# A change to a kernel

A Trainium2 kernel in Tile. Each change is traced through the code before it is run; then its result is given, and at the end why.

## The reference

~~~python
import numpy as np
import jax
import jax.numpy as jnp
def _softmax(x, axis=-1):
    return jax.nn.softmax(x, axis=axis)
def _gelu(x):
    return jax.nn.gelu(x, approximate=True)
def _silu(x):
    return jax.nn.silu(x)
def _sigmoid(x):
    return jax.nn.sigmoid(x)
def _layernorm(x, axis=-1, eps=1e-05):
    m = jnp.mean(x, axis=axis, keepdims=True)
    v = jnp.var(x, axis=axis, keepdims=True)
    return (x - m) / jnp.sqrt(v + eps)
def _scatter_add(tgt, idx, src, axis=0):
    return tgt.at[idx].add(src)
def _segment_sum(src, seg, n):
    return jax.ops.segment_sum(src, seg, n)
kernel_name = 'mk_gnn_resnorm_d1_gnn_r8_b32963'
def setup_inputs(seed: int=0):
    np.random.seed(seed)
    _w = jnp.asarray
    def _rec_inputs():
        import jax
        import jax.numpy as jnp
        _gk = jax.random.key(seed)
        x = -0.000202 + 1 * jax.random.normal(jax.random.fold_in(_gk, 1), (6250, 128), jnp.float32)
        src = jax.random.randint(jax.random.fold_in(_gk, 2), (100000,), 0, 6250, jnp.int32)
        dst = jax.random.randint(jax.random.fold_in(_gk, 3), (100000,), 0, 6250, jnp.int32)
        _o = jnp.argsort(dst, stable=True)
        src = src[_o]
        dst = dst[_o]
        edge_attr_4 = 0.000714719 + 1.00021 * jax.random.normal(jax.random.fold_in(_gk, 11), (100000, 4), jnp.float32)
        return (x, src, dst, edge_attr_4)
    x, src, dst, edge_attr_4 = _rec_inputs()
    def _L0_gnn_setup():
        import jax, jax.numpy as jnp
        import numpy as np
        N = 6250
        E = 100000
        H = 128
        ED = 4
        def layer_norm(x, g, b, eps=1e-05):
            mu = jnp.mean(x, axis=-1, keepdims=True)
            var = jnp.mean(jnp.square(x - mu), axis=-1, keepdims=True)
            return (x - mu) * jax.lax.rsqrt(var + eps) * g + b
        key = jax.random.key(seed)
        ks = jax.random.split(key, 12)
        def lin(k, fan_in, fan_out):
            bound = 1.0 / np.sqrt(fan_in)
            kw, kb = jax.random.split(k)
            W = jax.random.uniform(kw, (fan_in, fan_out), minval=-bound, maxval=bound, dtype=jnp.float32)
            b = jax.random.uniform(kb, (fan_out,), minval=-bound, maxval=bound, dtype=jnp.float32)
            return (W, b)
        node_features = jax.random.normal(ks[0], (N, H), dtype=jnp.float32)
        edge_index = jax.random.randint(ks[1], (2, E), 0, N, dtype=jnp.int32)
        edge_features = jax.random.normal(ks[2], (E, ED), dtype=jnp.float32)
        mW1, mb1 = lin(ks[3], 2 * H + ED, H)
        mW2, mb2 = lin(ks[4], H, H)
        uW1, ub1 = lin(ks[5], 2 * H, H)
        uW2, ub2 = lin(ks[6], H, H)
        ln_g = jnp.ones((H,), dtype=jnp.float32)
        ln_b = jnp.zeros((H,), dtype=jnp.float32)
        return {'node_features': node_features, 'edge_features': edge_features, 'mW1': mW1, 'mb1': mb1, 'mW2': mW2, 'mb2': mb2, 'uW1': uW1, 'ub1': ub1, 'uW2': uW2, 'ub2': ub2, 'ln_g': ln_g, 'ln_b': ln_b, 'edge_index': edge_index}
    _L0_gnn_all = _L0_gnn_setup()
    _L0_gnn_in = {k: v for k, v in _L0_gnn_all.items() if k in ('mW1', 'mb1', 'mW2', 'mb2', 'uW1', 'ub1', 'uW2', 'ub2', 'ln_g', 'ln_b')}
    del _L0_gnn_all
    return {'x': x, 'src': src, 'dst': dst, 'edge_attr_4': edge_attr_4, 'L0_gnn_mW1': _L0_gnn_in['mW1'], 'L0_gnn_mb1': _L0_gnn_in['mb1'], 'L0_gnn_mW2': _L0_gnn_in['mW2'], 'L0_gnn_mb2': _L0_gnn_in['mb2'], 'L0_gnn_uW1': _L0_gnn_in['uW1'], 'L0_gnn_ub1': _L0_gnn_in['ub1'], 'L0_gnn_uW2': _L0_gnn_in['uW2'], 'L0_gnn_ub2': _L0_gnn_in['ub2'], 'L0_gnn_ln_g': _L0_gnn_in['ln_g'], 'L0_gnn_ln_b': _L0_gnn_in['ln_b']}
def reference(x, src, dst, edge_attr_4, L0_gnn_mW1, L0_gnn_mb1, L0_gnn_mW2, L0_gnn_mb2, L0_gnn_uW1, L0_gnn_ub1, L0_gnn_uW2, L0_gnn_ub2, L0_gnn_ln_g, L0_gnn_ln_b):
    import jax
    import jax.numpy as jnp
    def _L0_gnn_ref(node_features, edge_features, mW1, mb1, mW2, mb2, uW1, ub1, uW2, ub2, ln_g, ln_b, edge_index):
        import jax, jax.numpy as jnp
        import numpy as np
        N = 6250
        E = 100000
        H = 128
        ED = 4
        def layer_norm(x, g, b, eps=1e-05):
            mu = jnp.mean(x, axis=-1, keepdims=True)
            var = jnp.mean(jnp.square(x - mu), axis=-1, keepdims=True)
            return (x - mu) * jax.lax.rsqrt(var + eps) * g + b
        src = edge_index[0]
        dst = edge_index[1]
        msg_in = jnp.concatenate([node_features[src], node_features[dst], edge_features], axis=1)
        h = jax.nn.silu(msg_in @ mW1 + mb1)
        messages = h @ mW2 + mb2
        aggregated = jax.ops.segment_sum(messages, dst, num_segments=N)
        upd_in = jnp.concatenate([node_features, aggregated], axis=1)
        u = jax.nn.silu(upd_in @ uW1 + ub1)
        updated = u @ uW2 + ub2
        return layer_norm(node_features + updated, ln_g, ln_b)
    edge_index = jnp.stack([src, dst])
    x = _layernorm(x + _L0_gnn_ref(x, edge_attr_4, L0_gnn_mW1, L0_gnn_mb1, L0_gnn_mW2, L0_gnn_mb2, L0_gnn_uW1, L0_gnn_ub1, L0_gnn_uW2, L0_gnn_ub2, L0_gnn_ln_g, L0_gnn_ln_b, edge_index), axis=-1)
    return x
~~~

## The kernel

This version passes the check below. Parts that the changes do not touch are left out, as marked.

~~~python
from contextlib import ExitStack
from bisect import bisect_right
from math import ceil, floor, prod, sqrt
import concourse.bass as bass
import concourse.tile as tile
from concourse import mybir
from concourse.masks import make_identity
from concourse._compat import with_exitstack
F32 = mybir.dt.float32
I32 = mybir.dt.int32
F16 = mybir.dt.float16
BF16 = mybir.dt.bfloat16
AF = mybir.ActivationFunctionType
OP = mybir.AluOpType
AX = mybir.AxisListType
ENG = mybir.EngineType
PSUM = bass.MemoryType.PSUM
DRAM = bass.MemoryType.DRAM
P = 128
EPS = 1e-5
IN_RANGE = "indices of nodes, which the reference takes to be in range"
@with_exitstack
def kernel_body(
    ctx: ExitStack,
    tc: tile.TileContext,
    x: bass.AP,
    src: bass.AP,
    dst: bass.AP,
    edge_attr: bass.AP,
    mW1: bass.AP,
    mb1: bass.AP,
    mW2: bass.AP,
    mb2: bass.AP,
    uW1: bass.AP,
    ub1: bass.AP,
    uW2: bass.AP,
    ub2: bass.AP,
    ln_g: bass.AP,
    ln_b: bass.AP,
    out: bass.AP,
):
    nc = tc.nc
    N, H = x.shape
    E, ED = edge_attr.shape
    assert H == P and mW1.shape[0] == 2 * H + ED
    NT = -(-N // P)
    NP = NT * P
    G = 8
    GE = G * P
    NG = -(-E // GE)
    assert NG <= P
    W = 80
    WS = 104
    NW = NP + W
    AW = 704
    K1 = W + ED
    RB = 14
    AHEAD = 4
    LEAD = 3
    PACE = 3.5
    NEAR = 2.5
    RAW = 5
    NM = 4
    NST = 3
    NC = 10
    EC = E // NC
    EQ = 80
    EJ = EC // EQ
    TI = -(-E // P)
    SQ = 112
    SK = NG * G // SQ
    assert NG % RB == 0 and EC * NC == E and EJ * EQ == EC and SQ * SK == NG * G
    BN = 4
    batches = [(BN * k, BN) for k in range(NT // BN - 1)]
    rest_t = NT - BN * len(batches)
    batches += [(NT - rest_t, rest_t - 2), (NT - 2, 2)]
    NB = len(batches)
    last = [G * k + G for k in range(NB - 2)] + [NG - 4, NG - 1]
    assert rest_t == 5 and last[NB - 3] == NG - 10
    Q0, QD, QN = 15, 4, 20
    by_sort = {Q0 + QD * q: q for q in range(QN)}
    listed = [g for g in range(NG) if g not in by_sort]
    GR = 4
    C = GE // GR
# ... lines 85 to 91 stand in the diff
    AC = NT // 4
    LISTS = 3
    assert RS <= P and W <= S0 and S0 + G * ED == P and listed[RAW] == RAW
    def turn_of(g):
        return listed.index(g)
    def stage_of(g):
        return next((j for j, l in enumerate(listed) if l >= g), len(listed))
    def x_stage(k):
        return stage_of(G * k - G - LEAD)
    def made_for(g):
        stage = stage_of(g) - 5 if g in by_sort else turn_of(g) - LEAD
        return max(k for k in range(NB) if k < 2 or x_stage(k) + 2 < stage)
    def ahead(g, n):
        i = listed.index(g) + n
        return listed[i] if i < len(listed) else NG
    def window(b, half):
        def edge(node, sign):
            q = node * GE / N
            return q + sign * (sqrt(16 * max(q - q * q / GE, 0.0) + SLACK) + 1.5)
        lo = max(floor(edge(b * P, -1)), half * HB)
        hi = min(ceil(edge(min(b * P + P - 1, N - 1), 1)) + 1, half * HB + HB)
        return lo, hi
    consts = ctx.enter_context(tc.tile_pool(name="consts", bufs=1))
    dram = ctx.enter_context(tc.tile_pool(name="dram", bufs=1, space=DRAM))
    def groups(n, g):
        return [(i, min(g, n - i)) for i in range(0, n, g)]
    def tiles_of(g):
        return min(G, TI - g * G)
    def batch_of(g):
        return next(k for k in range(NB) if g <= last[k])
    def bcast(name, row):
        t = consts.tile([P, H], F32, name=name)
        nc.sync.dma_start(t, row.rearrange("(o f) -> o f", o=1).to_broadcast([P, H]))
        return t
    work_at, product_at = [0], [None]
    def counted(ins, to, share=1.0):
        work_at.append(work_at[-1] + share * max(P, prod(to.shape[1:])))
        product_at.append(ins)
    def matmul(to, *operands, share=1.0, **flags):
        counted(nc.tensor.matmul(to, *operands, **flags), to, share)
    def transpose(to, *operands):
        counted(nc.tensor.transpose(to, *operands), to)
    edges = ExitStack()
    edges.enter_context(tc.manual_schedule())
    kept = edges.enter_context(tc.tile_pool(name="kept", bufs=1))
    gath = edges.enter_context(tc.tile_pool(name="gath", bufs=AHEAD + 2))
    work = edges.enter_context(tc.tile_pool(name="edge", bufs=2))
    node = edges.enter_context(tc.tile_pool(name="node", bufs=2))
    ps = edges.enter_context(tc.tile_pool(name="edge_ps", bufs=2, space=PSUM))
    ps1 = edges.enter_context(tc.tile_pool(name="one_ps", bufs=1, space=PSUM))
    start = ExitStack()
    first = start.enter_context(tc.tile_pool(name="first", bufs=1, side="right"))
    def wide():
        return ps.tile([P, G, P], F32, name="pre")
    def narrow():
        return ps1.tile([P, 2 * P], F32, name="pt")
    def bank():
        return ps1.tile([P, BN, P], F32, name="pn")
    src_l = first.tile([SQ, SK, P], I32, name="src_l")
    nf_e = E // P
    nc.sync.dma_start(src_l[:, 0, :], src[: SQ * P].rearrange("(p c) -> p c", c=P))
    nf = N // P
    w1 = consts.tile([P, 2, H], F32, name="w1")
    xs, xT = {}, {}
    def load_x(eng, k, pool, **kw):
        i0, n = batches[k]
        xs[k] = pool.tile([P, BN, H], F32, **kw)
        if i0 + n > nf:
            nc.vector.memset(xs[k][:, nf - i0, :], 0.0)
            eng.dma_start(xs[k][: N - nf * P, nf - i0, :], x[nf * P :])
        n = min(n, nf - i0)
        eng.dma_start(
            xs[k][:, :n, :], x[i0 * P : (i0 + n) * P].rearrange("(i p) c -> p i c", p=P)
        )
    def load_first(k):
        eng = nc.sync if k % 2 else nc.scalar
        if k < 2:
            load_x(eng, k, node, name="x", bufs=3)
        else:
            load_x(eng, k, first, name="xf", bufs=NX)
    load_first(0)
    load_first(1)
    nc.scalar.dma_start(w1, mW1[: 2 * H].rearrange("(s k) f -> k s f", k=P))
    NX = 8
# ... lines 176 to 179 left out
    w_row_i = first.tile([P, W], I32, name="w_row_i")
    nc.gpsimd.iota(w_row_i, pattern=[[1, W]], base=0, channel_multiplier=0)
    p_row_i = first.tile([P, G], I32, name="p_row_i")
# ... lines 183 to 185 left out
    src_0 = first.tile([SQ, P], F32, name="src_0")
# ... lines 187 to 210 left out
    floor_i = first.tile([1, NG], I32, name="floor_i")
    ceil_i = first.tile([1, (NB + 1) * G], I32, name="ceil_i")
# ... lines 213 to 218 left out
    pos_i = first.tile([R, C], I32, name="pos_i")
# ... lines 220 to 223 left out
    dst_l = first.tile([P, GE], I32, name="dst_l")
    full, rest = divmod(E, GE)
    low = full // 32 * 32
    if rest:
        nc.vector.memset(dst_l[low:NG], N)
    nc.sync.dma_start(dst_l[:low], dst[: low * GE].rearrange("(p j) -> p j", j=GE))
    for k in range(low, full):
# ... lines 231 to 239 left out
    A = kept.tile([P, NT, H], F32, name="A")
# ... lines 241 to 246 left out
    part_i = first.tile([P, 1], I32, name="part_i")
# ... lines 248 to 272 left out
    apart = first.tile([R, 1], F32, name="apart")
# ... lines 274 to 280 left out
    def lists_1():
        base_c = first.tile([NG, 1], F32, name="base_c")
        nc.vector.tensor_copy(base_c, dst_l[:, 0:1])
        rel_t = first.tile([P, GE], F32, name="rel_n")
# ... lines 285 to 291 left out
        for g in range(NG):
            k = made_for(g)
            usual = (g + G // 2) // G
            if k < usual and g >= G:
                nc.vector.memset(
                    ceil_i[:, g + G // 2 : g + G // 2 + 1],
                    sum(n for _, n in batches[: k + 1]) * P - W,
                )
    def lists_2():
# ... lines 301 to 311 left out
        base_f = first.tile([1, NG], F32, name="base_f")
        nc.vector.tensor_copy(base_f, to_row(parts["base_c"], NG))
        parts["base_f"] = base_f
    def lists_3():
# ... lines 316 to 319 left out
        off = first.tile([1, NG], F32, name="off")
# ... lines 321 to 323 left out
        lim = first.tile([1, NG], F32, name="lim")
# ... lines 325 to 327 left out
    def rest_of_sources():
        src_n = parts["src_n"] = first.tile([SQ, SK, P], F32, name="src_n")
# ... lines 330 to 337 left out
    def check_1():
        parts["far"] = first.tile([NG, 2], F32, name="far")
# ... lines 340 to 346 left out
    def check_3():
        off, lim = parts["off"], parts["lim"]
        worst = parts["worst"] = first.tile([1, 5], F32, name="worst")
# ... lines 350 to 363 left out
    turn = edges.enter_context(tc.tile_pool(name="turn", bufs=1))
# ... lines 365 to 370 left out
    def attribute_rows(c):
        t = turn.tile([EQ, ED, EJ], F32, name="ea_t")
        nc.scalar.copy(t, ea_l.pop(c).rearrange("q (j d) -> q d j", d=ED))
# ... lines 374 to 386 left out
    def turned_x(k, pt, pool, **kw):
# ... lines 388 to 391 left out
        nc.scalar.copy(xT[k][:, : n * P], pt[:, :n, :].rearrange("p i f -> p (i f)"))
# ... lines 393 to 405 left out
    def make_a(k, pm):
        i0, n = batches[k]
        product(k, 0, pm)
        nc.vector.tensor_copy(A[:, i0 : i0 + n], pm[:, :n])
        nc.sync.dma_start(by_node(tab_a)[:, i0 : i0 + n, :], A[:, i0 : i0 + n])
    def turned_first(k):
        pt = wide()
        if k < 2:
            turned_x(k, pt, node, name="xT", bufs=3)
        else:
            turned_x(k, pt, first, name="xT", bufs=2)
# ... lines 417 to 440 left out
    def fill_ends():
        zeros = first.tile([W, H], F32, name="zeros")
        nc.vector.memset(zeros, 0.0)
        nc.sync.dma_start(tab_b[NP:NW], zeros)
        pad = first.tile([ED, NG * GE - E], F32, name="pad")
# ... lines 446 to 469 left out
    def merged():
        pt = narrow()
        transpose(pt[:, :H], w2, ident)
        w2t = first.tile([P, H], F32, name="w2t")
        nc.scalar.copy(w2t, pt[:, :H])
        pw = narrow()
        matmul(pw[:, :H], w2t, u1[:, 1, :], start=True, stop=True)
        nc.scalar.copy(wc, pw[:, :H])
        pb = narrow()
        matmul(pb[0:1, :H], mb2_col, u1[:, 1, :], start=True, stop=True)
        nc.scalar.copy(bc_row, pb[0:1, :H])
# ... lines 481 to 495 left out
    def load_bases(g):
        for to, of, eng, top in ((bases, base_i, ENG.SP, NP), (offs, off_i, ENG.DVE, AW - W)):
            _, vals = nc.values_load_multi_w_load_instructions(
# ... lines 499 to 535 left out
    def turned_rows(g):
# ... lines 537 to 540 left out
        xg[g] = first.tile([P, G, P], F32, name="xg", bufs=2)
        nc.scalar.copy(xg[g], px)
# ... lines 543 to 587 left out
    def open_batch(k):
# ... lines 589 to 591 left out
        if k:
            width = batches[k - 1][1] * P
            c0 = AW - width
            nc.scalar.copy(acc[k][:, :c0], acc[k - 1][:, width:])
            nc.scalar.copy(deg[k][:, :c0], deg[k - 1][:, width:])
        nc.scalar.copy(acc[k][:, c0:], zero.to_broadcast([P, AW - c0]))
        nc.scalar.copy(deg[k][:, c0:], zero[0:1].to_broadcast([1, AW - c0]))
# ... lines 599 to 627 left out
    def node_u(k):
# ... lines 629 to 635 left out
        uT[k] = node.tile([P, BN, P], F32, name="uT", bufs=1)
        nc.scalar.activation(uT[k][:, :n].rearrange("p i f -> p (i f)"), p, AF.Silu, bias=ub1_col)
    def node_y(k):
        n = batches[k][1]
        u = uT.pop(k)
        py = bank()
# ... lines 642 to 644 left out
        y_sb[k] = node.tile([P, BN, H], F32, name="y", bufs=1)
# ... lines 646 to 655 left out
    def inverse(lo, hi, k=None):
        r = node.tile([P, 2, 2 * BN], F32, name="r")
        nc.scalar.activation(r[:, 0, lo:hi], var[:, lo:hi, 1], AF.Sqrt, bias=eps)
        if k is not None:
# ... lines 660 to 664 left out
        nc.vector.reciprocal(r[:, 0, lo:hi], r[:, 0, lo:hi])
        if hi > BN:
            nc.vector.scalar_tensor_tensor(
                r[:, 1, BN:hi], var[:, BN:hi, 0], -1.0, r[:, 0, BN:hi], op0=OP.mult, op1=OP.mult
            )
        return r
    def scaled(to, v, r, lo, n):
        for i in range(n):
            nc.scalar.activation(
# ... lines 674 to 676 left out
                bias=r[:, 1, lo + i : lo + i + 1],
                scale=r[:, 0, lo + i : lo + i + 1],
# ... lines 679 to 697 left out
    def node_stage(j):
# ... lines 699 to 709 left out
        for k in range(2, NB):
            if j == x_stage(k):
                load_x(nc.sync, k, node, name="x", bufs=3)
            if j == x_stage(k) + 1:
                turned_x(k, bank(), node, name="xT", bufs=3)
            if j == x_stage(k) + 2:
                make_b(k)
    def turned_lists():
        pt = selected()
        for f, of in enumerate((src_i, rel)):
            picked = first.tile([P, QN, G], F32, name="picked")
            nc.vector.tensor_copy(picked, of[:, Q0 : Q0 + QN * QD : QD, :])
# ... lines 722 to 729 left out
    def sort_steps():
# ... lines 731 to 734 left out
        sign = first.tile([R, 2 * LR - 1], F32, name="sign")
        keys = first.tile([R, 2, C], F32, name="keys")
# ... lines 737 to 742 left out
        def make():
# ... lines 744 to 749 left out
            bit = first.tile([R, LR], I32, name="bit")
# ... lines 751 to 760 left out
                rel_i, rel_i, P - 1, pos_i, op0=OP.bitwise_and, op1=OP.bitwise_or
            )
            nc.vector.scalar_tensor_tensor(
                natural.bitcast(I32), src_q, 18, rel_i,
                op0=OP.logical_shift_left, op1=OP.bitwise_or,
            )
            nc.vector.tensor_copy(keys[:, 0], natural)
        at = [0]
        def stage(d, turn, last):
            of = keys[:, at[0]]
            at[0] = 1 - at[0]
            to = natural if last else keys[:, at[0]]
            for u, op in ((0, OP.min), (1, OP.max)):
                nc.vector.tensor_tensor(cut(to, d, u), cut(of, d, 0), cut(of, d, 1, turn), op=op)
        def signed(s):
            nc.vector.tensor_scalar(natural, natural, sign[:, s : s + 1], None, op0=OP.mult)
        def across(x, turn):
            other = rel_q
            nc.vector.stream_shuffle(whole_q, whole, [p ^ x for p in range(32)])
            nc.vector.scalar_tensor_tensor(
                natural, other[:, ::-1] if turn else other, -1.0, natural, op0=OP.mult, op1=OP.max
            )
        def plain():
            nc.vector.tensor_scalar(keys[:, at[0]], natural, sign[:, 0:1], None, op0=OP.mult)
        todo = [make]
        for level in range(1, 11):
            if level > LC:
                x = (1 << (level - LC)) - 1
                plan = [(x, True, level - LC - 1)]
                plan += [(1 << k, False, k) for k in range(level - LC - 2, -1, -1)]
                s = None
                for x, turn, k in plan:
                    todo.append(lambda c=k if s is None else LR + k: signed(c))
                    s = k
                    todo.append(lambda x=x, turn=turn: across(x, turn))
                todo.append(plain)
            top = min(level, LC) - 1
            for d in range(top, -1, -1):
                turn = level <= LC and d == top and d > 0
                last = level >= LC and d == 0
                todo.append(lambda d=d, turn=turn, last=last: stage(d, turn, last))
        def spread():
            k = natural.bitcast(I32)
            U = dst_t[:R, : 4 * C].rearrange("r (f c) -> r f c", f=4)
            for f, (by, mask) in enumerate(((18, GE - 1), (10, P - 1), (7, G - 1), (0, P - 1))):
                nc.vector.tensor_scalar(
                    U[:, f, :], k, by, mask, op0=OP.logical_shift_right, op1=OP.bitwise_and
                )
            V = parts["rel_t"][:R].bitcast(F16)[:, : 4 * C].rearrange("r (f c) -> r f c", f=4)
            nc.vector.tensor_copy(V, U)
            nc.sync.dma_start(sd.rearrange("f (p c) -> p f c", c=C), V)
            nc.vector.tensor_copy(rel_q, U[:, 3])
        def turned_back():
            pt = narrow()
            for u in range(GT):
                transpose(pt[:, u * R : (u + 1) * R], rel_q[:, u * P : (u + 1) * P], ident[:R, :R])
            nc.vector.tensor_copy(
                rel_s.rearrange("c q (r u) -> c u (q r)", u=GT),
                pt[:, : GT * R].rearrange("c (u k) -> c u k", u=GT),
            )
        def distance():
            nc.vector.tensor_scalar(
                node_i, natural.bitcast(I32), 18, None, op0=OP.logical_shift_right
            )
            q = keys[:, 0]
            nc.vector.tensor_scalar(
                q, node_i, -float(GE), GE / N, op0=OP.add, op1=OP.mult
            )
            d = natural
            nc.vector.scalar_tensor_tensor(
                d, pos_i, -1.0 / P, q, op0=OP.mult, op1=OP.add
            )
            nc.vector.tensor_mul(d, d, d)
            s = rel_i.bitcast(F32)
            nc.vector.tensor_scalar(s, q, 16.0 / GE, -16.0, op0=OP.mult, op1=OP.add)
            nc.vector.tensor_mul(s, s, q)
            nc.vector.tensor_add(d, d, s)
            nc.vector.tensor_reduce(apart, d, AX.X, OP.max)
        return todo + [check_1, check_2, spread, distance, check_3, check_4], turned_back
    sel = []
    def prepare():
        pool = edges.enter_context(tc.tile_pool(name="sel", bufs=1, side="right"))
        t = {
            "O": lambda: pool.tile([P, G // 2, HB], BF16, name="O", bufs=3),
            "sc": lambda: pool.tile([P, 2, GE], F16, name="sc", bufs=2),
            "ar": lambda: pool.tile([P, GE], F16, name="ar"),
            "h": lambda: pool.tile([P, G, H], F32, name="h_s"),
            "hT": lambda: pool.tile([P, HB], F32, name="hT", bufs=2),
        }
        t["Oc"] = pool.tile([P, GE], F32, name="Oc")
        t["st"] = pool.tile([P, GE], F32, name="st_s")
        t["mv"] = [pool.tile([P, H], F32, name=f"mv_s{k}") for k in range(2)]
        t["at"] = pool.tile([P, P], F32, name="at_s")
        nc.vector.memset(t["st"][S0 - 32 : S0], 0.0)
        for m in t["mv"]:
            nc.vector.memset(m[S0 - 32 : S0], 0.0)
        nc.vector.memset(t["at"][:, :S0], 0.0)
        t["low"] = pool.tile([P, NT, H], BF16, name="A_low")
        t["first"] = pool.tile([P, AC + 1, 2, H], BF16, name="A_high")
        for i in range(G):
            for m in t["mv"]:
                nc.sync.dma_start(m[S0 + ED * i : S0 + ED * i + ED], mW1[2 * H :])
        sel.append(t)
    now = {}
    A_16 = A.rearrange("p i f -> p (i f)").bitcast(BF16).rearrange("p (i s f) -> p i s f", s=2, f=H)
    def parts_of(b):
        t = sel[0]
        upper = t["first"][:, b] if b < AC + 1 else A_16[:, b - AC - 1]
        return upper[:, 0], upper[:, 1], t["low"][:, b]
    def piece(c):
        b0 = c * AC + min(c, 1)
        n = AC if c else AC + 1
        upper = sel[0]["first"] if c == 0 else A_16[:, b0 - AC - 1 : b0 - 1]
        return A[:, b0 : b0 + n], upper, sel[0]["low"][:, b0 : b0 + n]
    def split_high(c):
        a, upper, _ = piece(c)
        nc.scalar.copy(upper[:, :, 0], a)
    def split_middle(c):
        a, upper, _ = piece(c)
        nc.vector.tensor_sub(a, a, upper[:, :, 0])
        nc.scalar.copy(upper[:, :, 1], a)
    def split_low(c):
        a, upper, low = piece(c)
        nc.vector.tensor_sub(low, a, upper[:, :, 1])
    def load_sorted(g):
        t, q = sel[0], by_sort[g]
        cols = slice(q * GE, (q + 1) * GE)
        need_bases(g)
        now["sc", g] = t["sc"]()
        nc.sync.dma_start(
            now["sc", g], sd[0:2, cols].rearrange("(o f) e -> o f e", o=1).to_broadcast([P, 2, GE])
        )
        now["ar"] = t["ar"]()
        nc.sync.dma_start(now["ar"][:W], sd[3:4, cols].to_broadcast([W, GE]))
        nc.sync.dma_start(now["ar"][S0:], sd[2:3, cols].to_broadcast([P - S0, GE]))
        nc.sync.dma_start(
            t["at"][:, S0:],
            edge_attr[g * GE : (g + 1) * GE].rearrange("(c a) d -> c (a d)", a=G),
        )
        nc.sync.dma_start(t["mv"][q % 2][:W], tab_b[bass.ds(bases[g], W), :])
    def sorted_matrices(g):
        t = sel[0]
        nc.vector.tensor_scalar(
            t["st"][:W],
            now["ar"][:W],
            p_col[:W],
            0.0,
            op0=OP.is_equal,
            op1=OP.add,
            accum_out=deg_col(g),
        )
        nc.vector.tensor_scalar(t["Oc"], now["sc", g][:, 1], p_col, None, op0=OP.is_equal)
    def picks(g, c):
        half, r0 = c // 2, c % 2 * (G // 2)
        O = sel[0]["O"]()
        key = now["sc", g][:, 0, half * HB : (half + 1) * HB]
        for j in range(G // 2):
            r = r0 + j
            if j < 2:
                nc.vector.tensor_scalar(
                    O[:, j], key, p_rows[:, r : r + 1], None, op0=OP.is_equal
                )
            else:
                nc.scalar.activation(O[:, j], key, AF.Square, bias=p_less[:, r : r + 1])
        nc.scalar.activation(O[:, 2:], O[:, 2:], AF.Relu, bias=ones[:, 0:1], scale=-1.0)
        now[c] = O
    def selected():
        return ps1.tile([P, HB], F32, name="po")
    def attribute_part(half):
        t = sel[0]
        cols = slice(half * HB, (half + 1) * HB)
        px = bank().rearrange("p i f -> p (i f)")
        matmul(px, t["at"], t["Oc"][:, cols], start=True, stop=True)
        nc.vector.scalar_tensor_tensor(
            t["st"][S0:, cols], now["ar"][S0:, cols], part[S0:], px[S0:],
            op0=OP.is_equal, op1=OP.mult,
        )
    def begin_half(g, half):
        t = sel[0]
        now["po"] = selected()
        matmul(
            now["po"], t["mv"][by_sort[g] % 2], t["st"][:, half * HB : (half + 1) * HB], start=True, stop=False
        )
    def select(c):
        half, r0 = c // 2, c % 2 * (G // 2)
        O, po = now.pop(c), now["po"]
        todo = []
        for b in range(NT):
            if r0 <= b % G < r0 + G // 2:
                lo, hi = window(b, half)
                if lo < hi:
                    todo.append((b, lo - half * HB, hi - half * HB))
        for i, (b, lo, hi) in enumerate(todo):
            for a in parts_of(b):
                last_one = c % 2 == 1 and i == len(todo) - 1 and a.tensor is sel[0]["low"].tensor
                matmul(
                    po[:, lo:hi], a, O[:, b % G - r0, lo:hi],
                    start=False, stop=last_one, share=1 / 3,
                )
    def sorted_hidden(half):
        now["hT", half] = sel[0]["hT"]()
        nc.scalar.activation(now["hT", half], now.pop("po"), AF.Silu)
    def turned_hidden(g, half):
        if half == 0:
            h_s[g] = sel[0]["h"]()
        px = bank().rearrange("p i f -> p (i f)")
        hT = now.pop(("hT", half))
        for i in range(G // 2):
            transpose(px[:, i * P : (i + 1) * P], hT[:, i * P : (i + 1) * P], ident)
        nc.scalar.copy(
            h_s[g][:, half * G // 2 : (half + 1) * G // 2].rearrange("p i f -> p (i f)"), px
        )
    def sorted_oh(g):
        oh[g] = ohbuf[NST]
        nc.vector.tensor_tensor(
            oh[g][:, :, :W],
            w_row[:, None, :].to_broadcast([P, G, W]),
            rel_s[:, by_sort[g], :, None].to_broadcast([P, G, W]),
            op=OP.is_equal,
        )
    def sorted_ahead(j):
        for k in by_sort:
            if j == stage_of(k) - 5:
                load_sorted(k)
    def sorted_first(j):
        for k in by_sort:
            if stage_of(k) == j:
                turned_hidden(k, 1)
    def sorted_before(j):
        for k in by_sort:
            if stage_of(k) == j:
                add(k, sums(k))
        for k in by_sort:
            d = stage_of(k) - j
            if d == 4:
                attribute_part(0)
            if d == 3:
                begin_half(k, 0)
                select(0)
                select(1)
                sorted_hidden(0)
            if d == 2:
                turned_hidden(k, 0)
                begin_half(k, 1)
                select(2)
            if d == 1:
                select(3)
                sorted_hidden(1)
                sorted_oh(k)
    def sorted_behind(j):
        for k in by_sort:
            d = stage_of(k) - j
            if d == 4:
                attribute_part(1)
        for k in by_sort:
            d = stage_of(k) - j
            if d == 5:
                sorted_matrices(k)
            if d in (5, 4, 3, 2):
                picks(k, 5 - d)
    def tables():
        steps = []
        def b_first(k):
            make_b(k)
            destinations(k)
        stages = [lists_1, lists_2, lists_3, rest_of_sources]
        stages += [lambda k=k: b_first(k) for k in range(2)]
        pt = {0: turned_first(0)}
        for k in range(NB):
            if k + 1 < NB:
                pt[k + 1] = turned_first(k + 1)
                if 2 + NX <= k + 1 + NX < NB:
                    load_first(k + 1 + NX)
            make_a(k, pt.pop(k)[:, BN:])
            for step in fills[2 * k : 2 * k + 2]:
                step()
            if k == 4:
                attributes(0)
            if k == 6:
                attribute_rows(0)
            if k >= LISTS and k - LISTS < len(stages):
                stages[k - LISTS]()
            elif k >= LISTS:
                if not steps:
                    steps, turned_back = sort_steps()
                for step in steps[:3]:
                    step()
                steps = steps[3:]
        return steps, turned_back
    todo, turned_back = tables()
    tables_end = work_at[-1]
    open_batch(0)
    for g in range(2):
        load(g)
        matrices(g)
    load(2)
    for g in range(2):
        turned_rows(g)
    before_rows(0)
    hidden(0)
    for j, g in enumerate(listed):
        begun[g] = work_at[-1]
        if g == 2:
            weights()
        if g == 5:
            merged()
        if g == SORTED:
# ... lines 1068 to 1074 stand in the diff
            at = stage_of(max(1, c * EC // GE - 9))
            if j == at:
                attributes(c)
            if j == at + 1:
                attribute_rows(c)
        sorted_ahead(j)
        sorted_first(j)
        if g + AHEAD >= RAW:
            fetch(ahead(g, AHEAD))
        if g + 2 < RAW:
            turned_rows(g + 2)
        load(ahead(g, LEAD))
        matrices(ahead(g, 2))
        for c in pieces:
            split_middle(c)
        if g < SORTED:
            n = -(-len(todo) // (SORTED - g))
            for step in todo[:n]:
                step()
            todo = todo[n:]
        if g == last[NB - 2] + 1:
            node_y(NB - 2)
        before_rows(ahead(g, 1))
        if g == last[NB - 2] + 1:
            r = inverse(0, 2 * BN, NB - 2)
            node_z(NB - 2, r)
            node_o(NB - 3, r)
        hidden(ahead(g, 1))
        if g == NG - 1:
            with_b(NB - 1)
            node_x(NB - 1)
        sorted_before(j)
        for c in pieces:
            split_low(c)
        add(g, sums(g))
        sorted_behind(j)
        node_stage(j)
        if g == last[NB - 2]:
            node_u(NB - 2)
    k = NB - 1
    n = batches[k][1]
    node_u(k)
    junk = node.tile([P, 1], F32, name="junk", bufs=1)
    nc.scalar.activation(junk, eps, AF.Sqrt)
    node_y(k)
    r = inverse(0, BN + batches[k - 1][1], k)
    node_z(k, r)
    node_o(k - 1, r)
    node_o(k, inverse(BN, BN + n))
    knots = [g for g in listed if g <= Q0 + 1 or g - 1 in by_sort or g > max(by_sort)]
    turns = [turn_of(g) for g in knots]
    for ins, g, i in paced:
        t = turn_of(g) + i / G
        t -= (PACE if g < NG - 2 else PACE - 1) + NEAR * max(0.0, 1 - (t - RAW - 1) / (2 * RAW))
        if g < RAW:
            until = tables_end * (G * g + i - 2) / (RAW * G - 2)
        else:
            k = bisect_right(turns, t) - 1
            share = (t - turns[k]) / (turns[k + 1] - turns[k])
            until = begun[knots[k]] + share * (begun[knots[k + 1]] - begun[knots[k]])
        tc.add_manual_dep(
            ins.ins,
            product_at[bisect_right(work_at, until) - 1].ins.name,
            mybir.DependencyInfo(mybir.DependencyClass.Sync, mybir.DependencyReason.DATA),
            reason="gathers go on with the products",
        )
    edges.close()
    ub2_b, g_b, b_b = late["ub2"], late["g"], late["b"]
    def update(pool, acc, deg, x_sb, xT):
        with ExitStack() as nodes:
            keep = nodes.enter_context(tc.tile_pool(name=f"keep{pool}", bufs=1))
            work = nodes.enter_context(tc.tile_pool(name=f"node{pool}", bufs=2))
            ps = nodes.enter_context(tc.tile_pool(name=f"node_ps{pool}", bufs=2, space=PSUM))
            y = keep.tile([P, NT, H], F32, name="y")
            mv = keep.tile([P, NT, 2], F32, name="mv")
            BG = 4
            def moments(dst_mv, v):
                st = work.tile([P, 6], F32, name="st")
                nc.vector.bn_stats(st, v)
                nc.vector.bn_aggr(dst_mv, st)
            for i0, n in groups(NT, BG):
                cols = slice(i0 * P, (i0 + n) * P)
                ps_a = ps.tile([P, BG * P], F32, name="ps_a")
                nc.tensor.matmul(ps_a[:, : n * P], w2, acc[:, cols], start=True, stop=False)
                nc.tensor.matmul(ps_a[:, : n * P], mb2_row, deg[:, cols], start=False, stop=True)
                aT = work.tile([P, BG * P], F32, name="aT")
                nc.vector.tensor_copy(aT[:, : n * P], ps_a[:, : n * P])
                ps_u = ps.tile([P, BG * P], F32, name="ps_u")
                nc.tensor.matmul(ps_u[:, : n * P], u1[:, 0, :], xT[:, cols], start=True, stop=False)
                nc.tensor.matmul(
                    ps_u[:, : n * P], u1[:, 1, :], aT[:, : n * P], start=False, stop=True
                )
                uT = work.tile([P, BG, P], F32, name="uT")
                nc.scalar.activation(
                    uT[:, :n].rearrange("p i f -> p (i f)"), ps_u[:, : n * P], AF.Silu, bias=ub1_col
                )
                ps_y = ps.tile([P, BG, H], F32, name="ps_y")
                for i in range(n):
                    nc.tensor.matmul(ps_y[:, i, :], uT[:, i, :], u2, start=True, stop=True)
                xu = work.tile([P, BG, H], F32, name="xu")
                nc.gpsimd.tensor_add(
                    xu[:, :n], x_sb[:, i0 : i0 + n, :], ub2_b[:, None, :].to_broadcast([P, n, H])
                )
                nc.vector.tensor_add(y[:, i0 : i0 + n, :], ps_y[:, :n], xu[:, :n])
                for i in range(n):
                    moments(mv[:, i0 + i, :], y[:, i0 + i, :])
            def inv_std(m, n):
                r = work.tile([P, 2, n], F32, name="r")
                nc.scalar.activation(r[:, 0, :], m[:, :, 1], AF.Sqrt, bias=eps)
                nc.vector.reciprocal(r[:, 0, :], r[:, 0, :])
                nc.vector.scalar_tensor_tensor(
                    r[:, 1, :], m[:, :, 0], -1.0, r[:, 0, :], op0=OP.mult, op1=OP.mult
                )
                return r
            def store(tile_, i0, n):
                m = min(i0 + n, nf) - i0
                if m > 0:
# ... lines 1192 to 1198 left out
            for i0, n in groups(NT, BO):
# ... lines 1200 to 1231 left out
    with tc.If(bad > 0):
        with tc.tile_pool(name="all", bufs=1) as whole:
            x_sb = whole.tile([P, NT, H], F32, name="x_sb")
# ... lines 1235 to 1244 left out
            with tc.tile_pool(name="turned", bufs=2, space=PSUM) as turned:
                for i in range(NT):
# ... lines 1247 to 1250 left out
def general(tc, tab_a, tab_b, src_i, rel, base_p, ea_d, p_col, ident, mW1, acc, deg):
    nc = tc.nc
    NP, H = tab_a.shape
    _, NG, G = src_i.shape
# ... lines 1255 to 1259 left out
    with ExitStack() as es:
        dram = es.enter_context(tc.tile_pool(name="g_dram", bufs=1, space=DRAM))
        keep = es.enter_context(tc.tile_pool(name="g_keep", bufs=1))
        ps = es.enter_context(tc.tile_pool(name="g_ps", bufs=1, space=PSUM))
# ... lines 1264 to 1319 left out
                before = keep.tile([P, P], F32, name="before")
# ... lines 1321 to 1377 left out
~~~

## The check

Each version is built for the chip and then run in the instruction-level simulator with its race detector on. The run must end, and the outputs must be finite and agree with the reference within bounds. A version can fail by a data race, a semaphore race, a deadlock, NaN or inf, wrong values, a read of memory that it has not written, or a refusal by the build. The simulator fills memory that was never written with NaN and refuses most reads of bytes that still belong to an earlier tile. Tile gives a tile its slot at its first write; tiles of one tag take their slots in the order in which the code first writes them, while other ready work may be reordered; a deadlock over slots is found when the kernel is built. The race detector takes semaphore waits and drains, with what follows from them, as order. Queue order serves between TensorE's matmuls and transposes, except in the row-tile case below; on another engine it does not order a compute instruction's write after an earlier compute instruction's read, whatever the distance. It also counts as data races, when nothing orders them, two engines on one PSUM bank and 32-partition quadrant, reads included; two matmuls from different row tiles of one tiling mode into one bank and quadrant; and two Pool instructions in which different Q7 cores both read or both write the same 16 partitions, the cores being counted from each operand's start partition. A wait on an engine's compute instruction covers its earlier compute instructions. Most reads of SBUF or PSUM bytes last written under another tensor's name are refused, padding included.

## Change 1, to the kernel above

~~~diff
--- before.py
+++ after.py
@@ -85,7 +85,7 @@
     GT = C // P
     R = QN * GR
     RS = -(-R // 32) * 32
-    SORTED = Q0 - 7
+    SORTED = Q0 - 6
     S0 = 96
     HB = GE // 2
     SLACK = 400.0
@@ -1068,7 +1068,7 @@
             turned_back()
             start.close()
             prepare()
-        pieces = [g - SORTED] if 0 <= g - SORTED < 4 else []
+        pieces = {0: [0], 1: [1], 2: [2, 3]}.get(g - SORTED, [])
         for c in pieces:
             split_high(c)
         for c in range(1, NC):
~~~

### Trace

1. The diff, hunk by hunk.
   - Hunk 1: `SORTED` goes from 8 to 9. It moves `turned_back()`, `start.close()` and `prepare()` one turn later, and it changes how the sort steps in `todo` are spread.
   - Hunk 2: `pieces` was one piece per turn (8, 9, 10, 11). Now turn 9 has [0], turn 10 has [1] and turn 11 has [2, 3]. It touches `A`, its bf16 view `A_16`, `A_high` and `A_low`.

2. Sizes. N = 6250 gives NT = 49 and AC = 12. E = 100000 gives NG = 98. `by_sort` is 15, 19, ..., 91, and `listed` is 0 to 14, 16, 17, 18, 20, and so on. `stage_of(15)` is 15, since `listed[15]` is 16.

3. Does `sel[0]` exist before its first use? `sorted_ahead` calls `load_sorted(15)` at j = 10, and `prepare()` runs at g = 9, at the head of that turn. `sorted_matrices(15)` and `picks(15, 0)` follow at j = 10. This closes.

4. Do the sort steps finish before `turned_back()`? For g < 9, `n = -(-len(todo) // (9 - g))`; at g = 8 the divisor is 1, so all the rest run. `turned_back()` at g = 9 reads a finished `rel_q`, and `sd` is written before j = 10.

5. Is a tile of `first` used after `start.close()`? `turned_rows` is called from the loop only while `g + 2 < RAW`, so through g = 2. The later close only lengthens the life of that pool. The exact space sum cannot be formed from the printed lines, but both pools keep their sizes.

6. Are the splits done before `select`? For group 15, `begin_half` and `select(0)` fall at d = 3, j = 12. `split_low` of pieces 2 and 3 is issued at turn 11, as piece 3's was before. The deadline holds.

7. Storage of each piece, from `piece(c)`:
   - c = 0: A blocks 0..12, upper in `A_high`.
   - c = 1: b0 = 13, A blocks 13..24, upper `A_16[:, 0:12]`, over the bytes of A blocks 0..11.
   - c = 2: b0 = 25, A blocks 25..36, upper `A_16[:, 12:24]`, over blocks 12..23.
   - c = 3: b0 = 37, A blocks 37..48, upper `A_16[:, 24:36]`, over blocks 24..35.
   Each piece thus puts its upper parts over the fp32 data of the previous piece. That piece must have passed `split_low` first.

8. Turns 9 and 10: piece 0 completes high, middle and low at turn 9, then piece 1 writes blocks 0..11 at turn 10. Piece 2's high at turn 11 writes blocks 12..23 after piece 1's low. These are sound.

9. Turn 11, pieces [2, 3]. The loop `for c in pieces: split_high(c)` issues high(2), then high(3). High(3) writes `upper[:, :, 0]` into blocks 24..35. Blocks 25..35 are still piece 2's unsplit `a`. Only afterwards does `split_middle(2)` do `nc.vector.tensor_sub(a, a, upper[:, :, 0])`. The first 64 floats of each of those blocks are already pairs of bf16 values from piece 3.

10. Could tracked dependencies repair it? They preserve the written order, write by high(3) and then read by middle(2). So there is no race, and the wrong order is enforced.

11. What follows: middle(2) stores fp32 residues over piece 3's s = 0 bf16 values. `split_middle(3)` then reads those bytes as bf16, so every even element is the low 16 bits of an fp32 residue. Those bits come from a bf16 pattern shifted and mixed by the subtraction. For A entries in [1, 2) the exponent bits are 01111111. A left shift by one, or a carry from an aligned smaller operand into the top bit, gives exponent 255, an inf or NaN. Some 98000 words (11 x 128 x 64 is about 90000) make some such hits very likely; near misses give values near 1e38.

12. Does finite garbage cancel? Middle(3) subtracts the corrupt s = 0, so the three parts may partly cancel for finite values, but inf or NaN remains. `select` multiplies `parts_of(b)` by zeros and ones; NaN times zero is NaN, so it spreads over the window's columns of `po`, through Silu and the sums into nodes.

13. Weighing: ordering, slots and pool lifetime close. The fault in step 9 is certain on every schedule. It destroys piece 2's values and reinterprets raw mantissa bits as bf16. Non-finite values are the expected first symptom, with finite wrong values the alternative should no pattern reach exponent 255.

Verdict before the run: it produces NaN or inf (chance of passing: 3 in 100).

### Result

The version produced NaN or inf.

~~~text
NonfiniteError: A_265 has 114 nan elements, 0.0579833984375%
~~~

## Trying a fix

Steps 9 and 11 found it. The share 0.0579833984375% makes 114 NaNs out of 196608 elements, which is 12 x 128 x 128, the size of piece 3's `upper[:, :, 0]` in `A`. Piece 3 may start only after `split_low(2)`.

~~~diff
--- before.py
+++ after.py
@@ -1070,5 +1070,5 @@
             prepare()
         pieces = {0: [0], 1: [1], 2: [2, 3]}.get(g - SORTED, [])
-        for c in pieces:
+        for c in pieces[:1]:
             split_high(c)
         for c in range(1, NC):
@@ -1086,5 +1086,5 @@
         load(ahead(g, LEAD))
         matrices(ahead(g, 2))
-        for c in pieces:
+        for c in pieces[:1]:
             split_middle(c)
         if g < SORTED:
@@ -1106,4 +1106,7 @@
         sorted_before(j)
         for c in pieces:
+            if c in pieces[1:]:
+                split_high(c)
+                split_middle(c)
             split_low(c)
         add(g, sums(g))
~~~

At turn 11 piece 2 now ends with `split_low(2)` before `split_high(3)` overwrites blocks 24 to 35. Piece 3 still ends in that turn, before `select(0)` at turn 12. No tile is added, and the extra waits between the scalar and vector queues follow written order, so they form no cycle. The remaining risk is a fault from the later `prepare()` that the NaNs hid, which the printed lines make unlikely. Chance of passing: 89 in 100.

The patched version passed the check.

The pass confirms that the patch cures the fault: `split_high(3)` now follows `split_low(2)`; the patched version was not run on a chip. Two pieces still finish in turn 11, so the change stands, but their phases no longer interleave. The try's count of 196608 also fits `a` of pieces 1 to 3, so it does not single out `upper[:, :, 0]`. No fault from the later `prepare()` appeared.

## Why change 1 failed

The rule comes from the code: storage may be reused only after its last reader, which for a piece's fp32 blocks is `split_low`. Before the change, one piece per turn passed `split_low` before the next `split_high`. `split_middle(3)` also wrote middle parts over the second 64 floats of blocks 25 to 35 before `split_low(2)` read them. Dependencies keep the written order, so a chip would compute corrupt values too (not run).

The trace in hindsight. The verdict was right. Steps 7 and 9 decided it: the block ranges, and `split_high(3)` issued ahead of `split_middle(2)`. Step 11 is false in "Some 98000 words": 11 × 128 × 64 is 90112, as its own bracket nearly says. Its account of which bit patterns reach exponent 255 is a guess in part, and a left shift by one of an entry in [1, 2) gives 255 only where the top mantissa bit is 1. The sentence of step 7 that begins "Each piece thus" is loose: piece 0 uses `A_high`, and blocks 12 and 24, which pieces 2 and 3 reuse, belong to pieces 0 and 1. The result settles the doubt left in step 13, whether any pattern would be non-finite. Step 9 stopped at the first overwrite; the second, by the copy into `upper[:, :, 1]` for piece 3, was not named. Step 5 could not form the space sum; the failing version did get past the build, and the patched version passed with the same tiles.

To carry over. When work on pieces that reuse each other's storage is batched into one turn, write out the byte range each phase writes and check, phase by phase, that the old values in that range have had their last read.
